# A change to a kernel

A Trainium2 kernel in raw Bass. Each change is traced through the code before it is run; then its result is given, and at the end why.

## The inputs

The reference program's inputs, by name, type and shape:

~~~text
x: float32 [1, 2048, 256]
ctx_1024: float32 [1, 1601, 256]
_lenS2: int32 [1]
L0_xattn_ln_g: float32 [256]
L0_xattn_ln_b: float32 [256]
L0_xattn_Wq: float32 [256, 1024]
L0_xattn_bq: float32 [1024]
L0_xattn_Wk: float32 [256, 1024]
L0_xattn_bk: float32 [1024]
L0_xattn_Wv: float32 [256, 1024]
L0_xattn_bv: float32 [1024]
L0_xattn_Wo: float32 [1024, 256]
L0_xattn_bo: float32 [256]
L0_ffn_gate_w: float32 [8, 256]
L0_ffn_w1: float32 [8, 512, 256]
L0_ffn_w2: float32 [8, 256, 512]
L0_ffn_w3: float32 [8, 512, 256]
~~~

## The kernel

This version passes the check below. Parts that the changes do not touch are left out, as marked.

~~~python
from contextlib import ExitStack
import concourse.bass as bass
from concourse import mybir
P = 128
F32 = mybir.dt.float32
BF16 = mybir.dt.bfloat16
I32 = mybir.dt.int32
U32 = mybir.dt.uint32
ALU = mybir.AluOpType
ACT = mybir.ActivationFunctionType
AX_X = mybir.AxisListType.X
S, D, H, HD = 2048, 256, 16, 64
L = 1601
E, FF = 8, 512
EPS = 1e-5
DT = D // P
KT = -(-L // P)
LP = KT * P
ST = S // P
PAIRS = H // 2
QC = 512
CH = S // QC
QT = QC // P
VW = 2 * HD + 1
# ... lines 25 to 29 left out
WC = 2 * DT * FF + FT * D
MT = (2 * S + E * (P - 1)) // P
KEY_TILES = (10, 11, 12, 13)
class Plan:
    def __init__(self, kt):
# ... lines 35 to 48 left out
        self.block_parts = QT * len(self.parts)
# ... lines 50 to 55 left out
    def parts_of(self, s):
# ... lines 57 to 59 left out
        ahead, at = (2, 0) if m == self.groups - 1 else (1, m + 1)
        return [(i + ahead, n // len(self.parts), n % len(self.parts)) for n in self.parts_at[at]]
# ... lines 62 to 75 left out
def for_key_count(engine, length, program):
    count = engine.value_load(length)
    def choose(plans):
# ... lines 79 to 81 left out
        with engine.If(count <= plans[0] * P):
# ... lines 83 to 86 left out
def need(eng, sem, index, per, count, least=0):
    if isinstance(index, int):
        if per * index + count > 0:
            eng.wait_ge(sem, per * index + count)
    else:
        assert per * least + count > 0
        eng.wait_ge(sem, index * per + count)
def hi_half(ap):
    return ap.bitcast(BF16)
def build(nc, x, ctx_in, length, g, b, w_pairs, b_pairs, bv_pairs, wo, bo, gate, w_exp, rope, keypos, consts, out):
    o_dram = nc.dram_tensor("attention_out", [S, H * HD], F32, kind="Internal").ap()
    x_slots = nc.dram_tensor("expert_inputs", [MT * P, 2 * D], BF16, kind="Internal").ap()
    y_slots = nc.dram_tensor("expert_outputs", [MT * P, D], F32, kind="Internal").ap()
    with ExitStack() as whole:
        def sem(name):
            return whole.enter_context(nc.semaphore(name))
        def maker(stack):
            def sb(name, shape, dt=F32):
                return stack.enter_context(nc.sbuf_tensor(name, shape, dt))
# ... lines 106 to 108 left out
        sb, _ = maker(whole)
        cst = sb("cst", [P, 2 * P + KT + E + E * E + ST + MT])
        zeroed = sem("slots_zeroed")
# ... lines 112 to 115 left out
        with ExitStack() as upto_attend:
# ... lines 117 to 123 left out
            invalid = sb("invalid", [P, LP], BF16)
            validc = sb("validc", [P, KT])
            prepare(nc, sem, maker, locals())
# ... lines 127 to 133 stand in the diff
    NT = KT + ST
    with ExitStack() as ctx:
        sb, pb = maker(ctx)
        zeros = sb("zeros", [P, 2 * D], BF16)
        Z = sb("Z", [P, NT, D])
        keyb = sb("keyb", [P, LP])
        valid = sb("valid", [P, LP])
        len_i = sb("len_i", [P, 1], I32)
# ... lines 142 to 170 left out
        with nc.Block() as block:
            @block.sync
            def _(sp):
                full = (L // P) * P
                sp.dma_start(Z[:, 0:L // P, :], ctx_in[0, 0:full, :].rearrange("(t p) d -> p t d", p=P)).then_inc(ctx_loaded, 16)
                sp.wait_ge(tail_clear, 1)
                sp.dma_start(Z[0:L - full, KT - 1, :], ctx_in[0, full:L, :]).then_inc(ctx_loaded, 16)
                sp.dma_start(Z[:, KT:NT, :], x[0].rearrange("(t p) d -> p t d", p=P)).then_inc(x_loaded, 16)
                sp.dma_start(ropeq[:], rope.rearrange("c p s -> p c s")).then_inc(rope_loaded, 16)
# ... lines 180 to 186 stand in the diff
                act.dma_start(len_i[:], length.partition_broadcast(P)).then_inc(small_loaded, 16)
                act.dma_start(gb[:, 0, :], g.rearrange("(c p) -> p c", p=P), allow_slow_non_contiguous=True).then_inc(small_loaded, 16)
                act.dma_start(gb[:, 1, :], b.rearrange("(c p) -> p c", p=P), allow_slow_non_contiguous=True).then_inc(small_loaded, 16)
                act.dma_start(keyb[:], keypos.partition_broadcast(P)).then_inc(small_loaded, 16)
                act.wait_ge(consts_made, 1)
                for r, (a, z) in enumerate(((0, NT), (KT, NT))):
# ... lines 193 to 195 left out
                for n, (hi, lo, d, t, k, at) in enumerate(turns):
# ... lines 197 to 204 left out
            def _(dve):
# ... lines 206 to 211 left out
                dve.tensor_scalar(valid[:], keyb[:], len_f[:, 0:1], None, ALU.is_lt).then_inc(valid_made, 1)
                dve.tensor_scalar(invalid[:], keyb[:], len_f[:, 0:1], None, ALU.is_ge)
                dve.tensor_scalar(validc[:], cst[:, P:P + KT], len_f[:, 0:1], None, ALU.is_lt)
                for r, (a, z) in enumerate(((0, NT), (KT, NT))):
# ... lines 216 to 230 left out
                    for t in range(a, z):
                        ins = dve.tensor_scalar(Z[:, t, :], Z[:, t, :], mv[:, r, t, 0:1], rstd[:, r, t:t + 1],
                                                ALU.subtract, ALU.mult)
                    ins.then_inc(normed, 1)
                for n, (hi, lo, d, t, k, at) in enumerate(turns):
                    dve.wait_ge(hi_made, n + 1)
                    dve.tensor_tensor(lo[:, d, t * P:(t + k) * P], T32[:, n % 2, 0:k * P],
                                      hi[:, d, t * P:(t + k) * P], ALU.subtract).then_inc(lo_made, 1)
            @block.gpsimd
            def _(pool):
                pool.memset(zeros[:], 0.0).then_inc(zeros_made, 1)
                pool.wait_ge(valid_made, 1)
                pool.wait_ge(rope_loaded, 16)
                for c in range(2):
                    pool.tensor_tensor(ropek[:, c, :], ropeq[:, c, 0:LP], valid[:], ALU.mult)
            @block.tensor
            def _(pe):
                pe.wait_ge(small_loaded, 80)
                pe.wait_ge(normed, 1)
                for n, (hi, lo, d, t, k, at) in enumerate(turns):
                    if at and turns[n - 1][5] == 0:
# ... lines 252 to 254 left out
                    for j in range(k):
                        ins = pe.transpose(tp[n % NB][:, j, :], Z[:, at + t + j, d * P:(d + 1) * P], ident)
                    ins.then_inc(turned, 1)
def attend(nc, sem, maker, have):
    XH, XL, CHI, CLO, ropeq, ropek, invalid, validc, ident_b = (have[k] for k in (
        "XH", "XL", "CHI", "CLO", "ropeq", "ropek", "invalid", "validc", "ident_b"))
    w_pairs, b_pairs, bv_pairs, o_dram = (have[k] for k in ("w_pairs", "b_pairs", "bv_pairs", "o_dram"))
    length = have["length"].unsqueeze(0)
    with ExitStack() as ctx:
        sb, pb = maker(ctx)
# ... lines 265 to 325 left out
        def body(program, loop_engine):
            with loop_engine.Fori(0, PAIRS - 1) as p:
                program(p, False)
            program(PAIRS - 1, True)
        with nc.Block() as block:
            @block.tensor
            def _(pe):
                def program(pl):
# ... lines 334 to 383 left out
                    def times_v(p, s):
# ... lines 385 to 394 left out
                        for j, (n, t) in enumerate(pl.tiles_of(s)):
                            hi = hi_half(prob[:, s % PRING, j, :])
                            for qt in range(QT):
                                at = (qt % 2) * VW
# ... lines 399 to 406 left out
                    def slot(p, s, last):
# ... lines 408 to 424 left out
                    pe.sem_inc(pv_done, PRING)
# ... lines 426 to 438 left out
            def _(act):
                def program(pl):
                    def load_weights(pair, least=0):
                        need(act, w_lo_made, pair, 1, 0, least)
                        act.dma_start(w32[:], w_pairs[bass.ds(pair, 1)].rearrange("a p k c n -> p (a k) c n")).then_inc(w_loaded, 16)
                        need(act, pj_read_act, pair, QK_UNITS, 0, least)
                        act.dma_start(bqk[:], b_pairs[bass.ds(pair, 1)].rearrange("a p k -> p (a k)")).then_inc(w_loaded, 16)
                        need(act, v_masked, pair, pl.v_units, 0, least)
                        act.dma_start(bvb[:], bv_pairs[bass.ds(pair, 1)].rearrange("a c -> (a c)").partition_broadcast(P)).then_inc(w_loaded, 16)
# ... lines 448 to 495 left out
                    def slot(p, s, last):
# ... lines 497 to 514 left out
                    act.sem_inc(exp_done, 2)
                    act.sem_inc(o_copied, 1)
# ... lines 517 to 526 left out
            def _(dve):
                def program(pl):
                    def cosines(pair, u, least=0):
# ... lines 530 to 532 left out
                        dve.tensor_tensor(by_cos[:, 0:n], q32[:, u % 2, 0:n], (ropeq, ropek)[kind][:, 0, cols], ALU.mult).then_inc(cos_done, 1)
                    def turn(pair, u, least=0):
                        kind, cols, n = pl.unit_block(u)
                        need(dve, cos_done, pair, QK_UNITS, u + 1, least)
                        need(dve, sin_done, pair, QK_UNITS, u + 1, least)
                        need(dve, qk_lo_made, pair, QK_UNITS, u - 1, least)
                        if kind == 0:
                            dve.tensor_tensor(turned[:, u % 2, 0:n], by_cos[:, 0:n], by_sin[:, 0:n], ALU.add).then_inc(turn_done, 1)
                            return
                        dve.tensor_tensor(turned_raw[:, 0:n], by_cos[:, 0:n], by_sin[:, 0:n], ALU.add).then_inc(raw_done, 1)
                        need(dve, raw_done, pair, 4, u - 4 + 1, least)
                        if u == 4:
                            dve.tensor_copy(key0[:], turned_raw[:, 0:1]).then_inc(key0_made, 1)
                            need(dve, key0_made, pair, 1, 1, least)
                        dve.scalar_tensor_tensor(out=turned[:, u % 2, 0:n], in0=invalid[:, cols], scalar=key0[:, 0:1],
                                                 in1=turned_raw[:, 0:n], op0=ALU.mult, op1=ALU.add).then_inc(turn_done, 1)
                    def v_mask(pair, v, least=0):
# ... lines 550 to 553 left out
                        dve.tensor_tensor(v32[:, 0:n, :], pj[:, 0:n * P].rearrange("p (t c) -> p t c", t=n),
                                          bvb[:].unsqueeze(1).to_broadcast([P, n, P]), ALU.add).then_inc(pj_read_dve, 1)
                        need(dve, pj_read_dve, pair, pl.v_units, v + 1, least)
                        dve.tensor_tensor(v32m[:, 0:n, :], v32[:, 0:n, :],
                                          validc[:, ts[0]:ts[-1] + 1].unsqueeze(2).to_broadcast([P, n, P]), ALU.mult).then_inc(v_masked, 1)
                    def v_lo(pair, v, least=0):
                        ts = pl.v_tiles(v)
                        need(dve, v_hi_made, pair, pl.v_units, v + 1, least)
                        for a in range(2):
                            ins = dve.tensor_tensor(next_v[:, a, ts[0]:ts[-1] + 1, 0:HD], v32m[:, 0:len(ts), a * HD:(a + 1) * HD],
# ... lines 564 to 576 left out
                    def max_column(p, b_):
                        need(dve, part_read, p, BLOCKS * pl.block_parts, pl.block_parts * (b_ + 1) + 1)
                        need(dve, row_ready, p, BLOCKS, b_)
                        dve.tensor_reduce(max_col[:], part_max[:, b_ % 2, :, 0:len(pl.parts)], AX_X, ALU.max).then_inc(col_made, 1)
                    def low(p, s):
                        g = pl.gsize[s % pl.groups]
                        need(dve, exp_done, p, BLOCKS * pl.kt, pl.tiles_of(s)[-1][0] + 1 + 2)
                        dve.tensor_tensor(prob_lo[:, s % PRING, 0:g, :], prob[:, s % PRING, 0:g, :],
                                          hi_half(prob[:, s % PRING, 0:g, :])[:, :, 1::2], ALU.subtract).then_inc(lo_dve, 1)
# ... lines 586 to 588 left out
                    def slot(p, s, last):
# ... lines 590 to 608 left out
                    dve.sem_inc(part_read, 1)
# ... lines 610 to 626 left out
            def _(pool):
                def program(pl):
                    def split_weights(pair, least=0):
                        need(pool, w_hi_made, pair, 1, 1, least)
                        pool.tensor_tensor(w_lo[:], w32[:], w_hi[:], ALU.subtract).then_inc(w_lo_made, 1)
                    def sines(pair, u, least=0):
# ... lines 633 to 635 left out
                        pool.tensor_tensor(by_sin[:, 0:n], q32s[:, u % 2, 0:n], (ropeq, ropek)[kind][:, 1, cols], ALU.mult).then_inc(sin_done, 1)
                    def qk_lo(pair, u, least=0):
                        kind, cols, n = pl.unit_block(u)
                        need(pool, qk_hi_made, pair, QK_UNITS, u + 1, least)
                        pool.tensor_tensor(next_lo[kind][:, cols], turned[:, u % 2, 0:n], next_hi[kind][:, cols],
                                          ALU.subtract).then_inc(qk_lo_made, 1)
                    def low(p, s):
                        g = pl.gsize[s % pl.groups]
                        need(pool, exp_done, p, BLOCKS * pl.kt, pl.tiles_of(s)[-1][0] + 1 + 2)
                        pool.tensor_tensor(prob_lo[:, s % PRING, 0:g, :], prob[:, s % PRING, 0:g, :],
                                           hi_half(prob[:, s % PRING, 0:g, :])[:, :, 1::2], ALU.subtract).then_inc(lo_pool, 1)
# ... lines 647 to 651 left out
                    def output(p, i):
                        need(pool, rden_made, p, BLOCKS, i + 1)
                        pool.tensor_tensor(o_sum[:], o_raw[:, i % 2, :, 0:HD], o_raw[:, i % 2, :, HD:2 * HD], ALU.add).then_inc(o_summed, 1)
                        need(pool, o_summed, p, BLOCKS, i + 1)
                        need(pool, o_stored[i % 2], p, 16 * BLOCKS // 2, 16 * (i // 2 + 1))
                        pool.tensor_tensor(o_out[:, i % 2, :, :], o_sum[:], rden[:, i % 2, :].unsqueeze(2).to_broadcast([P, QT, HD]),
                                           ALU.mult).then_inc(o_made, 1)
                    def slot(p, s, last):
# ... lines 660 to 673 left out
                    pool.sem_inc(o_made, 2)
# ... lines 675 to 682 left out
            def _(sp):
                def program(pl):
# ... lines 685 to 697 left out
                    def load_k(pair, a):
                        need(sp, qk_lo_made, pair, QK_UNITS, 8, 0 if isinstance(pair, int) else 1)
# ... lines 700 to 704 left out
                    def load_v(pair, a):
                        need(sp, v_lo_made, pair, pl.v_units, pl.v_units, 0 if isinstance(pair, int) else 1)
                        sp.dma_start(VV[a][:, 0:pl.kt, :], next_v[:, a, 0:pl.kt, :]).then_inc(v_loaded[a], 16)
                    def store(p, i):
# ... lines 709 to 711 left out
                        sp.dma_start(rows[:, :, bass.ds(p * P + a * HD, HD)], o_out[:, i % 2, :, :]).then_inc(o_stored[i % 2], 16)
                    def pair(p, last):
                        for s in range(LAG, BLOCKS * pl.groups + LAG):
                            if s % pl.groups == 1 and s > pl.groups:
                                store(p, s // pl.groups - 1)
                            if last:
# ... lines 718 to 727 left out
                        if not last:
# ... lines 729 to 731 left out
                    for i in range(2):
                        sp.sem_inc(o_stored[i], 16)
# ... lines 734 to 740 left out
                    body(pair, sp)
                    for i in range(2):
                        sp.wait_ge(o_stored[i], 16 + 16 * PAIRS * BLOCKS // 2)
                for_key_count(sp, length, program)
def experts(nc, sem, maker, have):
    x, wo, bo, gate, w_exp, o_dram, out = (have[k] for k in ("x", "wo", "bo", "gate", "w_exp", "o_dram", "out"))
    ident, ident_b, eps_col, rank8, cst, x_slots, y_slots, zeroed = (have[k] for k in (
        "ident", "ident_b", "eps_col", "rank8", "cst", "x_slots", "y_slots", "zeroed"))
    with ExitStack() as both:
        sb, _ = maker(both)
        x1 = sb("x1", [P, ST, D])
        yrows = sb("yrows", [P, ST, 2 * D], BF16)
# ... lines 753 to 757 left out
def project_out(nc, sem, maker, have):
    x, wo, bo, gate, o_dram, ident, eps_col, x1, yrows, logits = (have[k] for k in (
        "x", "wo", "bo", "gate", "o_dram", "ident", "eps_col", "x1", "yrows", "logits"))
    w_exp, we_hi, we_lo = (have[k] for k in ("w_exp", "we_hi", "we_lo"))
    HALF = WC // 2
    J = H * HD // P
    with ExitStack() as ctx:
        sb, pb = maker(ctx)
# ... lines 766 to 768 left out
        wo32 = sb("wo32", [P, J, D])
        wo_hi = sb("wo_hi", [P, J, D], BF16)
        wo_lo = sb("wo_lo", [P, J, D], BF16)
        bob = sb("bob", [P, D])
# ... lines 773 to 777 left out
        normed = sb("normed2", [P, 2, D])
# ... lines 779 to 792 left out
            "yt_ready", "yf_made", "y_hi_made", "y_lo_made", "gp_ready", "gp_read"))
        we_loaded = [sem("we_loaded0"), sem("we_loaded1")]
# ... lines 795 to 801 stand in the diff
                sp.dma_start(wo32[:], wo.rearrange("(j p) d -> p j d", p=P)).then_inc(wo_loaded, 16)
                for t in range(ST):
# ... lines 804 to 807 left out
            def _(act):
                act.dma_start(x1[:], x[0].rearrange("(t p) d -> p t d", p=P)).then_inc(in_loaded, 16)
# ... lines 810 to 816 left out
                for step in range(STEPS):
                    t = step
                    if t < ST:
                        act.wait_ge(ot_ready, t + 1)
# ... lines 821 to 831 stand in the diff
                            act.wait_ge(gp_ready, t - 1)
                        act.activation(YF[:, t % 2, :, :], yt[:, 0:DT, :], ACT.Copy).then_inc(yf_made, 1)
                        act.activation(yrows[:, t, 0:D], normed[:, t % 2, :], ACT.Copy).then_inc(y_hi_made, 1)
                    n = step
# ... lines 836 to 843 left out
            def _(pool):
                pool.wait_ge(wo_hi_made, 1)
                pool.tensor_tensor(wo_lo[:], wo32[:], wo_hi[:], ALU.subtract).then_inc(wo_lo_made, 1)
                pool.wait_ge(in_loaded, 48)
                pool.tensor_tensor(x1[:], x1[:], bob[:].unsqueeze(1).to_broadcast([P, ST, D]), ALU.add).then_inc(bias_added, 1)
                for step in range(STEPS):
                    n = step
# ... lines 851 to 857 stand in the diff
            @block.vector
            def _(dve):
                for step in range(STEPS):
                    t = step
                    if t < ST:
# ... lines 863 to 869 stand in the diff
                        dve.wait_ge(wp_ready, t + 1)
                        dve.tensor_tensor(x1[:, t, :], wp[t % 2][:, 0:D], x1[:, t, :], ALU.add).then_inc(x1_made, 1)
                        dve.wait_ge(x1_made, t + 1)
# ... lines 873 to 879 stand in the diff
                        dve.wait_ge(rs_made, t + 1)
                        if t >= 2:
                            dve.wait_ge(yt_ready, t - 1)
# ... lines 883 to 889 stand in the diff
            @block.tensor
            def _(pe):
                for step in range(STEPS):
                    t = step
# ... lines 894 to 900 left out
                    t = step - 1
                    if 0 <= t < ST:
# ... lines 903 to 906 left out
                            pe.wait_ge(x1_made, t - 1)
                        steps = [(z, w, j) for j in range(J) for z, w in ((OH, wo_hi), (OH, wo_lo), (OL, wo_hi))]
# ... lines 909 to 915 stand in the diff
                            pe.wait_ge(yf_made, t)
# ... lines 917 to 923 stand in the diff
                            pe.wait_ge(gp_read, t)
                        for d in range(DT):
                            ins = pe.matmul(gp[:, 0:E], YF[:, t % 2, d, :], gate_sb[:, d, :], start=d == 0, stop=d == DT - 1)
                        ins.then_inc(gp_ready, 1)
def mixture(nc, sem, maker, have):
    out, x1, yrows, we_hi, we_lo, logits = (have[k] for k in ("out", "x1", "yrows", "we_hi", "we_lo", "logits"))
    cst, rank8, ident_b, x_slots, y_slots, zeroed = (have[k] for k in ("cst", "rank8", "ident_b", "x_slots", "y_slots", "zeroed"))
    at = P + KT + E
    rows_before = cst[:, at:at + P]
    experts_before = cst[:, at + P:at + P + E * E]
    multiples = cst[:, at + P + E * E:at + P + E * E + ST]
    tile_numbers = cst[:, at + P + E * E + ST:at + P + E * E + ST + MT]
# ... lines 936 to 942 stand in the diff
        pick = [sb(f"pick{i}", [P, ST, E]) for i in range(2)]
        top = sb("top", [P, 4, ST])
        ew = sb("ew", [P, 4, ST])
# ... lines 946 to 948 left out
        count = sb("count", [P, E])
        filled = sb("filled", [P, E, ST])
# ... lines 951 to 961 stand in the diff
        hid = sb("hid", [P, 2, FF])
# ... lines 963 to 969 stand in the diff
        pht = [pb(f"pht{i}", [P, 2, FT, P], BF16) for i in range(2)]
        py = [pb(f"py{i}", [P, 512]) for i in range(2)]
# ... lines 972 to 978 stand in the diff
        silu_made = sem("silu_made")
        hid_made = sem("hid_made")
        hid_lo_made = sem("hid_lo_made")
        ht_ready = sem("ht_ready")
        ht_hi_made, ht_lo_made = sem("ht_hi_made"), sem("ht_lo_made")
# ... lines 984 to 990 stand in the diff
            with engine.Fori(0, TURNS) as q:
                program(q, range(1, TURN + 1), False)
            program(TURNS, range(1, MT - TURNS * TURN), True)
# ... lines 994 to 1001 stand in the diff
                    sp.dma_start(y_slots[bass.ds((q * TURN + i) * P, P), :], y_out[:, i % 2, :]).then_inc(y_stored[i % 2], 16)
                def turn(q, tiles_, last):
                    for j in tiles_:
                        if not last or j + 2 < tiles_.stop:
                            load(j + 2, q)
# ... lines 1007 to 1020 stand in the diff
            @block.scalar
            def _(act):
                def silu(i, q=0):
                    need(act, up1_ready, q, TURN, i + 1)
                    need(act, hid_made, q, TURN, i)
                    act.activation(act_s[:, i % 2, :], p1[:], ACT.Silu).then_inc(silu_made, 1)
                def results(i, q=0):
                    need(act, ht_ready, q, TURN, i + 1)
                    need(act, down_ready, q, TURN, i + 1)
                    act.activation(hT[:, i % 2, 0, :, :], pht[0][:, 0, :, :], ACT.Copy).then_inc(ht_hi_made, 1)
                    need(act, down_ready, q, TURN, i + 1 + 2)
                    need(act, y_stored[i % 2], q, 8 * TURN, 16 * (i // 2) + 16)
                    act.activation(y_out[:, i % 2, :], py[i % 2][:, 0:D], ACT.Copy).then_inc(y_made, 1)
                def turn(q, tiles_, last):
                    for j in tiles_:
                        silu(j, q)
                        results(j - 1, q)
                act.sem_inc(y_made, 2)
                act.sem_inc(ht_hi_made, 1)
                act.wait_ge(routed, 1)
                act.activation(ew[:, 0, :], top[:, 2, :], ACT.Exp).then_inc(exp_made, 1)
                silu(0)
                body(turn, act)
# ... lines 1044 to 1074 stand in the diff
                def then(ins):
                    chain[0] += 1
                    ins.then_inc(picked, 1)
                    dve.wait_ge(picked, chain[0])
                def choose():
                    ranks = rank8.unsqueeze(1).to_broadcast([P, ST, E])
                    left = logits
                    for k in range(2):
                        def wide(row):
                            return top[:, row, :].unsqueeze(2).to_broadcast([P, ST, E])
                        then(dve.tensor_reduce(top[:, k, :], left[:], AX_X, ALU.max))
                        then(dve.tensor_tensor(g8[0][:], left[:], wide(k), ALU.is_ge))
                        then(dve.tensor_tensor(g8[1][:], g8[0][:], ranks, ALU.mult))
                        then(dve.tensor_reduce(top[:, 3, :], g8[1][:], AX_X, ALU.max))
                        then(dve.tensor_tensor(pick[k][:], g8[1][:], wide(3), ALU.is_equal))
                        if k == 0:
                            then(dve.scalar_tensor_tensor(out=g8[2][:], in0=pick[0][:], scalar=-3e38, in1=logits[:],
                                                          op0=ALU.mult, op1=ALU.add))
                            left = g8[2]
                    dve.tensor_tensor(chosen[:], pick[0][:], pick[1][:], ALU.add).then_inc(chosen_made, 1)
                    dve.tensor_tensor(top[:, 2, :], top[:, 1, :], top[:, 0, :], ALU.subtract).then_inc(routed, 1)
                def place():
                    dve.wait_ge(counted, 1)
                    then(dve.tensor_copy(count[:], py[0][:, 0:E]))
                    then(dve.tensor_tensor(filled[:], count[:].unsqueeze(2).to_broadcast([P, E, ST]),
                                           multiples.unsqueeze(1).to_broadcast([P, E, ST]), ALU.is_gt))
                    then(dve.tensor_reduce(tiles[:, 0, :], filled[:], AX_X, ALU.add))
                    then(dve.tensor_tensor(tri[:], tiles[:, 0, :].unsqueeze(1).to_broadcast([P, E, E]),
                                           experts_before.rearrange("p (a b) -> p a b", b=E), ALU.mult))
                    then(dve.tensor_reduce(tiles[:, 1, :], tri[:], AX_X, ALU.add))
                    then(dve.tensor_scalar(tiles[:, 3, :], tiles[:, 1, :], float(P), None, ALU.mult))
                    then(dve.tensor_tensor(slot_of[:], pc[:, 0:ST * E].rearrange("p (t e) -> p t e", e=E),
                                           tiles[:, 3, :].unsqueeze(1).to_broadcast([P, ST, E]), ALU.add))
# ... lines 1108 to 1125 stand in the diff
                def hidden(i, q=0):
# ... lines 1127 to 1132 stand in the diff
                    dve.tensor_copy(hT[:, i % 2, 1, :, :], pht[1][:, 0, :, :]).then_inc(ht_lo_made, 1)
                def turn(q, tiles_, last):
                    for j in tiles_:
                        turn_low(j - 1, q)
# ... lines 1137 to 1142 stand in the diff
                dve.memset(ones_b[:], 1.0)
                choose()
                place()
                weights()
# ... lines 1147 to 1163 stand in the diff
                    need(pe, x_tile[i % 2], q, 8 * TURN, 16 * (i // 2 + 1))
                    need(pe, xt_made, q, TURN, i)
                    for h in range(2):
                        for d in range(DT):
                            ins = pe.transpose(pxt[:, h, d, :], x_in[:, i % 2, (h * DT + d) * P:(h * DT + d + 1) * P], ident_b[:])
                    ins.then_inc(xt_ready, 1)
                def up(expert, which, i, q=0):
                    need(pe, xt_made, q, TURN, i + 1)
                    if which == 0:
                        need(pe, silu_made, q, TURN, i)
                    else:
                        need(pe, hid_made, q, TURN, i + 1)
                    steps = [(h, w, d) for d in range(DT) for h, w in ((0, we_hi), (0, we_lo), (1, we_hi))]
                    for n, (h, w, d) in enumerate(steps):
                        at = which * W3 + d * FF
                        ins = pe.matmul((p1, p3)[which][:], xT[:, i % 2, h, d, :],
                                        w[:, bass.ds(expert, 1), at:at + FF].rearrange("p a c -> p (a c)"),
                                        start=n == 0, stop=n == len(steps) - 1)
                    ins.then_inc((up1_ready, up3_ready)[which], 1)
                def turn_hidden(i, q=0):
                    need(pe, hid_lo_made, q, TURN, i + 1)
                    need(pe, ht_hi_made, q, TURN, i + 1)
                    need(pe, ht_lo_made, q, TURN, i + 1)
                    for f in range(FT):
                        pe.transpose(pht[0][:, 0, f, :], hi_half(hid[:, i % 2, :])[:, 2 * f * P + 1:2 * (f + 1) * P:2], ident_b[:])
                    for f in range(FT):
                        ins = pe.transpose(pht[1][:, 0, f, :], hid_lo[:, i % 2, f * P:(f + 1) * P], ident_b[:])
                    ins.then_inc(ht_ready, 1)
                def down(expert, i, q=0):
                    need(pe, ht_hi_made, q, TURN, i + 1 + 1)
                    need(pe, ht_lo_made, q, TURN, i + 1 + 1)
                    need(pe, y_made, q, TURN, i + 1)
                    for f in range(FT):
                        for n, (h, w) in enumerate(((0, we_hi), (0, we_lo), (1, we_hi))):
                            at = W2 + f * D
                            ins = pe.matmul(py[i % 2][:, 0:D], hT[:, i % 2, h, f, :],
                                            w[:, bass.ds(expert, 1), at:at + D].rearrange("p a c -> p (a c)"),
                                            start=f == 0 and n == 0, stop=f == FT - 1 and n == 2)
                    ins.then_inc(down_ready, 1)
                def turn(q, tiles_, last):
                    def owner_of(j):
                        return pe.value_load(owner[0:1, bass.ds(q * TURN + j, 1)], min_val=0, max_val=E - 1)
                    before, mine = owner_of(0), owner_of(1)
                    for j in tiles_:
                        up(mine, 0, j, q)
                        turn_hidden(j - 1, q)
                        up(mine, 1, j, q)
                        if not last or j + 1 < tiles_.stop:
                            turn_x(j + 1, q)
                        down(before, j - 1, q)
                        if j + 1 < tiles_.stop:
                            before, mine = mine, owner_of(j + 1)
                pe.sem_inc(down_ready, 2)
                pe.wait_ge(chosen_made, 1)
                pe.matmul(pc[:, 0:ST * E], before_b[:], chosen[:].rearrange("p t e -> p (t e)"), start=True, stop=False)
                for t in range(ST - 1):
                    pe.matmul(pc[:, (t + 1) * E:ST * E], ones_b[:], chosen[:, t:t + 1, :].to_broadcast([P, ST - 1 - t, E]),
# ... lines 1221 to 1224 left out
                pe.wait_ge(owner_made, 1)
                first = pe.value_load(owner[0:1, 0:1], min_val=0, max_val=E - 1)
# ... lines 1227 to 1230 left out
                body(turn, pe)
                turn_hidden(MT - 1)
                down(pe.value_load(owner[0:1, MT - 1:MT], min_val=0, max_val=E - 1), MT - 1)
# ... lines 1234 to 1276 left out
~~~

## The check

Each version is built for the chip and then run in the instruction-level simulator with its race detector on. The run must end, and the outputs must be finite and agree with the reference within bounds. A version can fail by a data race, a semaphore race, a deadlock, NaN or inf, wrong values, a read of memory that it has not written, or a refusal by the build. The simulator fills memory that was never written with NaN and refuses most reads of bytes that still belong to an earlier tile. The race detector takes semaphore waits and drains, with what follows from them, as order. Queue order serves between TensorE's matmuls and transposes, except in the row-tile case below; on another engine it does not order a compute instruction's write after an earlier compute instruction's read, whatever the distance. It also counts as data races, when nothing orders them, two engines on one PSUM bank and 32-partition quadrant, reads included; two matmuls from different row tiles of one tiling mode into one bank and quadrant; and two Pool instructions in which different Q7 cores both read or both write the same 16 partitions, the cores being counted from each operand's start partition. A wait on an engine's compute instruction covers its earlier compute instructions. Most reads of SBUF or PSUM bytes last written under another tensor's name are refused, padding included.

## Change 1, to the kernel above

~~~diff
--- before.py
+++ after.py
@@ -127,7 +127,7 @@
             attend(nc, sem, maker, locals())
         experts(nc, sem, maker, locals())
 def prepare(nc, sem, maker, have):
-    x, ctx_in, length, g, b, x_slots, zeroed = (have[k] for k in ("x", "ctx_in", "length", "g", "b", "x_slots", "zeroed"))
+    x, ctx_in, length, g, b, x_slots, y_slots, zeroed = (have[k] for k in ("x", "ctx_in", "length", "g", "b", "x_slots", "y_slots", "zeroed"))
     rope, keypos, consts, cst = (have[k] for k in ("rope", "keypos", "consts", "cst"))
     XH, XL, CHI, CLO, ropeq, ropek, invalid, validc, ident_b, eps_col, ident = (have[k] for k in (
         "XH", "XL", "CHI", "CLO", "ropeq", "ropek", "invalid", "validc", "ident_b", "eps_col", "ident"))
@@ -180,7 +180,9 @@
                 sp.wait_ge(zeros_made, 1)
                 sp.dma_start(x_slots.rearrange("(t p) c -> p t c", p=P),
                              zeros[:].unsqueeze(1).to_broadcast([P, MT, 2 * D])).then_inc(zeroed, 16)
-                sp.wait_ge(zeroed, 16)
+                sp.dma_start(y_slots.rearrange("(t p) c -> p t c", p=P),
+                             zeros[:].bitcast(F32).unsqueeze(1).to_broadcast([P, MT, D])).then_inc(zeroed, 16)
+                sp.wait_ge(zeroed, 32)
             @block.scalar
             def _(act):
                 act.dma_start(cst[:], consts).then_inc(small_loaded, 16)
@@ -795,7 +797,7 @@
         we_hi_made, we_lo_made = sem("we_hi_made"), sem("we_lo_made")
         def half(w, n):
             return w[:, n // 2, (n % 2) * HALF:(n % 2 + 1) * HALF]
-        STEPS = ST + 4
+        STEPS = ST + 5
         with nc.Block() as block:
             @block.sync
             def _(sp):
@@ -821,11 +823,11 @@
                         if t >= 2:
                             act.wait_ge(wp_ready, t - 1)
                         act.activation(OH[:, t % 2, :, :], ot[t % 2][:].rearrange("p b k c -> p (b k) c"), ACT.Copy).then_inc(oh_made, 1)
-                    t = step - 1
+                    t = step - 2
                     if 0 <= t < ST:
                         act.wait_ge(mv_made, t + 1)
                         act.activation(std[:, t % 2:t % 2 + 1], mv[:, t % 2, 1:2], ACT.Sqrt, bias=eps_col[:]).then_inc(sd_made, 1)
-                    t = step - 3
+                    t = step - 4
                     if 0 <= t < ST:
                         act.wait_ge(yt_ready, t + 1)
                         if t >= 2:
@@ -851,7 +853,7 @@
                     if n < 2 * E:
                         pool.wait_ge(we_hi_made, n + 1)
                         pool.tensor_tensor(half(we_lo, n), we32[:, n % 2, :], half(we_hi, n), ALU.subtract).then_inc(we_lo_made, 1)
-                    t = step - 3
+                    t = step - 4
                     if 0 <= t < ST:
                         pool.wait_ge(y_hi_made, t + 1)
                         pool.tensor_tensor(yrows[:, t, D:2 * D], normed[:, t % 2, :], yrows[:, t, 0:D], ALU.subtract).then_inc(y_lo_made, 1)
@@ -863,7 +865,7 @@
                         dve.wait_ge(oh_made, t + 1)
                         dve.tensor_tensor(OL[:, t % 2, :, :], ot[t % 2][:].rearrange("p b k c -> p (b k) c"), OH[:, t % 2, :, :],
                                           ALU.subtract).then_inc(ol_made, 1)
-                    t = step - 1
+                    t = step - 2
                     if 0 <= t < ST:
                         if t == 0:
                             dve.wait_ge(bias_added, 1)
@@ -873,7 +875,7 @@
                         dve.bn_stats(stats[:, t % 2, :], x1[:, t, :]).then_inc(st_made, 1)
                         dve.wait_ge(st_made, t + 1)
                         dve.bn_aggr(mv[:, t % 2, :], stats[:, t % 2, :]).then_inc(mv_made, 1)
-                    t = step - 2
+                    t = step - 3
                     if 0 <= t < ST:
                         dve.wait_ge(sd_made, t + 1)
                         dve.reciprocal(rstd[:, t % 2:t % 2 + 1], std[:, t % 2:t % 2 + 1]).then_inc(rs_made, 1)
@@ -883,7 +885,7 @@
                             dve.wait_ge(y_lo_made, t - 1)
                         dve.tensor_scalar(normed[:, t % 2, :], x1[:, t, :], mv[:, t % 2, 0:1], rstd[:, t % 2:t % 2 + 1],
                                           ALU.subtract, ALU.mult).then_inc(nm_made, 1)
-                    t = step - 4
+                    t = step - 5
                     if 0 <= t < ST:
                         dve.wait_ge(gp_ready, t + 1)
                         dve.tensor_copy(logits[:, t, :], gp[:, 0:E]).then_inc(gp_read, 1)
@@ -909,7 +911,7 @@
                         for n, (z, w, j) in enumerate(steps):
                             ins = pe.matmul(wp[t % 2][:, 0:D], z[:, t % 2, j, :], w[:, j, :], start=n == 0, stop=n == len(steps) - 1)
                         ins.then_inc(wp_ready, 1)
-                    t = step - 3
+                    t = step - 4
                     if 0 <= t < ST:
                         pe.wait_ge(nm_made, t + 1)
                         if t >= 1:
@@ -917,7 +919,7 @@
                         for d in range(DT):
                             ins = pe.transpose(yt[:, d, :], normed[:, t % 2, d * P:(d + 1) * P], ident)
                         ins.then_inc(yt_ready, 1)
-                    t = step - 4
+                    t = step - 5
                     if 0 <= t < ST:
                         pe.wait_ge(yf_made, t + 1)
                         if t >= 1:
@@ -936,7 +938,6 @@
     W3, W2 = DT * FF, 2 * DT * FF
     TURN = 6
     TURNS = (MT - 2) // TURN
-    GT = 2
     with ExitStack() as ctx:
         sb, pb = maker(ctx)
         g8 = [sb(f"g8_{i}", [P, ST, E]) for i in range(3)]
@@ -951,11 +952,19 @@
         tiles = sb("tiles", [P, 4, E])
         tri = sb("tri", [P, E, E])
         slot_of = sb("slot_of", [P, ST, E])
-        slot_f = sb("slot_f", [P, 2, ST])
+        slot_f = sb("slot_f", [P, 4, ST])
         slot = sb("slot", [P, 2, ST], U32)
+        first_low = sb("first_low", [P, 2, ST])
+        ew_part = sb("ew_part", [P, 4, ST])
+        ew_by = sb("ew_by", [P, 2, ST])
         ended = sb("ended", [1, MT, E])
         owner_f = sb("owner_f", [1, 2, MT])
         owner = sb("owner", [1, MT], I32)
+        scatter_f = sb("scatter_f", [1, 2, MT])
+        scatters = sb("scatters", [1, MT], I32)
+        below_f = sb("below_f", [1, 2, MT])
+        stores_f = sb("stores_f", [1, 2, 4])
+        stores = sb("stores", [1, 4], I32)
         x_in = sb("x_in", [P, 2, 2 * D], BF16)
         xT = sb("xT", [P, 2, 2, DT, P], BF16)
         act_s = sb("act_s", [P, 2, FF])
@@ -963,7 +972,8 @@
         hid_lo = sb("hid_lo", [P, 2, FF], BF16)
         hT = sb("hT", [P, 2, 2, FT, P], BF16)
         y_out = sb("y_out", [P, 2, D])
-        picked_y = sb("picked_y", [P, 2, 2 * GT, D])
+        y_low = yrows[:].rearrange("p t c -> p (t c)").bitcast(F32).rearrange("p (t d) -> p t d", d=D)
+        y_high = sb("y_high", [P, ST, D])
         p1 = pb("p1", [P, FF])
         p3 = pb("p3", [P, FF])
         pxt = pb("pxt", [P, 2, DT, P], BF16)
@@ -972,7 +982,9 @@
         pc = pb("pc", [P, 512])
         routed, picked, exp_made, chosen_made, counted, slots_made, owner_made = (sem(n) for n in (
             "routed", "picked", "exp_made", "chosen_made", "counted", "slots_made", "owner_made"))
-        scattered = sem("scattered")
+        scattered_low, scattered_high = sem("scattered_low"), sem("scattered_high")
+        rows_placed = sem("rows_placed")
+        load_turn = sem("load_turn")
         x_tile = [sem("x_tile0"), sem("x_tile1")]
         xt_ready, xt_made = sem("xt_ready"), sem("xt_made")
         up1_ready, up3_ready = sem("up1_ready"), sem("up3_ready")
@@ -984,7 +996,9 @@
         down_ready = sem("down_ready")
         y_made = sem("y_made")
         y_stored = [sem("y_stored0"), sem("y_stored1")]
-        gathered = [sem(f"gathered{i}") for i in range(2)]
+        low_gathered = sem("low_gathered")
+        high_gathered = [sem(f"high_gathered{c}") for c in range(CH)]
+        stores_seen = sem("stores_seen")
         weighted = sem("weighted")
         stored = sem("stored")
         def body(program, engine):
@@ -994,8 +1008,11 @@
         with nc.Block() as block:
             @block.sync
             def _(sp):
-                def load(i, q=0, least=0):
-                    need(sp, xt_ready, q, TURN, i - 1, least)
+                def load(i, q=0):
+                    if not isinstance(q, int) or i >= 2:
+                        need(sp, xt_ready, q, TURN, i - 1)
+                    sp.sem_inc(load_turn, 1)
+                    sp.wait_ge(rows_placed, sp.value_load(scatters[0:1, bass.ds(q * TURN + i, 1)], min_val=1, max_val=2))
                     sp.dma_start(x_in[:, i % 2, :], x_slots[bass.ds((q * TURN + i) * P, P), :]).then_inc(x_tile[i % 2], 16)
                 def store(i, q=0):
                     need(sp, y_made, q, TURN, i + 1 + 2)
@@ -1007,14 +1024,15 @@
                         store(j - 1, q)
                 for i in range(2):
                     sp.sem_inc(y_stored[i], 16)
-                sp.wait_ge(scattered, 16 * 2 * ST)
+                sp.wait_ge(owner_made, 1)
+                sp.wait_ge(scattered_low, 16 * ST)
                 load(0)
                 load(1)
                 load(2)
                 body(turn, sp)
                 store(MT - 1)
                 for c in range(CH):
-                    sp.wait_ge(weighted, 2 * QT * (c + 1))
+                    sp.wait_ge(weighted, ST + QT * (c + 1))
                     sp.dma_start(out[0, c * QC:(c + 1) * QC, :].rearrange("(t p) d -> p t d", p=P),
                                  x1[:, c * QT:(c + 1) * QT, :]).then_inc(stored, 16)
                 sp.wait_ge(stored, 16 * CH)
@@ -1044,31 +1062,32 @@
                 results(MT - 1)
             @block.gpsimd
             def _(pool):
-                def low(i, q=0):
-                    need(pool, hid_made, q, TURN, i + 1 + 1)
-                    pool.tensor_tensor(hid_lo[:, i % 2, :], hid[:, i % 2, :], hi_half(hid[:, i % 2, :])[:, 1::2],
-                                       ALU.subtract).then_inc(hid_lo_made, 1)
-                def turn(q, tiles_, last):
-                    for j in tiles_:
-                        low(j, q)
-                pool.wait_ge(zeroed, 16)
+                def gather(into, k, t, done):
+                    pool.indirect_dma_start(into[:, t, :], None, y_slots,
+                                            bass.IndirectOffsetOnAxis(slot[:, k, t:t + 1], 0)).then_inc(done, 16)
+                def wait_stores(k):
+                    for i in range(2):
+                        at = 2 * k + i
+                        count = pool.value_load(stores[0:1, at:at + 1], min_val=16, max_val=16 * MT)
+                        pool.wait_ge(y_stored[i], count)
+                        pool.sem_inc(stores_seen, 1)
+                pool.sem_inc(rows_placed, 1)
+                pool.wait_ge(zeroed, 32)
                 pool.wait_ge(slots_made, 1)
+                for k in range(2):
+                    for t in range(ST):
+                        pool.indirect_dma_start(x_slots, bass.IndirectOffsetOnAxis(slot[:, k, t:t + 1], 0),
+                                                yrows[:, t, :], None).then_inc((scattered_low, scattered_high)[k], 16)
+                pool.wait_ge(scattered_high, 16 * ST)
+                pool.sem_inc(rows_placed, 1)
+                pool.wait_ge(owner_made, 1)
+                pool.wait_ge(scattered_low, 16 * ST)
+                wait_stores(0)
                 for t in range(ST):
-                    for k in range(2):
-                        pool.indirect_dma_start(x_slots, bass.IndirectOffsetOnAxis(slot[:, k, t:t + 1], 0),
-                                                yrows[:, t, :], None).then_inc(scattered, 16)
-                low(0)
-                body(turn, pool)
-                for i in range(2):
-                    pool.wait_ge(y_stored[i], 16 + 16 * ((MT + 1 - i) // 2))
-                for n in range(ST // GT):
-                    if n >= 2:
-                        pool.wait_ge(weighted, 2 * GT * (n - 1))
-                    for t in range(GT):
-                        for k in range(2):
-                            pool.indirect_dma_start(picked_y[:, n % 2, 2 * t + k, :], None, y_slots,
-                                                    bass.IndirectOffsetOnAxis(slot[:, k, n * GT + t:n * GT + t + 1], 0)
-                                                    ).then_inc(gathered[n % 2], 16)
+                    gather(y_low, 0, t, low_gathered)
+                wait_stores(1)
+                for t in range(ST):
+                    gather(y_high, 1, t, high_gathered[t // QT])
             @block.vector
             def _(dve):
                 chain = [0]
@@ -1108,18 +1127,37 @@
                     for k in range(2):
                         then(dve.tensor_tensor(g8[k][:], slot_of[:], pick[k][:], ALU.mult))
                         then(dve.tensor_reduce(slot_f[:, k, :], g8[k][:], AX_X, ALU.add))
-                    dve.tensor_copy(slot[:], slot_f[:]).then_inc(slots_made, 1)
+                    then(dve.tensor_tensor(slot_f[:, 2, :], slot_f[:, 0, :], slot_f[:, 1, :], ALU.min))
+                    then(dve.tensor_tensor(slot_f[:, 3, :], slot_f[:, 0, :], slot_f[:, 1, :], ALU.max))
+                    dve.tensor_copy(slot[:], slot_f[:, 2:4, :]).then_inc(slots_made, 1)
                     then(dve.tensor_tensor(tiles[:, 2, :], tiles[:, 1, :], tiles[:, 0, :], ALU.add))
                     then(dve.tensor_tensor(ended[:], tile_numbers[0:1, :].unsqueeze(2).to_broadcast([1, MT, E]),
                                            tiles[0:1, 2, :].unsqueeze(1).to_broadcast([1, MT, E]), ALU.is_ge))
                     then(dve.tensor_reduce(owner_f[:, 0, :], ended[:], AX_X, ALU.add))
                     then(dve.tensor_scalar(owner_f[:, 1, :], owner_f[:, 0, :], float(E - 1), None, ALU.min))
-                    dve.tensor_copy(owner[:], owner_f[:, 1, :]).then_inc(owner_made, 1)
+                    then(dve.tensor_copy(owner[:], owner_f[:, 1, :]))
+                    then(dve.tensor_scalar(scatter_f[:, 0, :], tile_numbers[0:1, :], tiles[0:1, 2, 0:1], None, ALU.is_ge))
+                    then(dve.tensor_scalar(scatter_f[:, 1, :], scatter_f[:, 0, :], 1.0, None, ALU.add))
+                    then(dve.tensor_copy(scatters[:], scatter_f[:, 1, :]))
+                    for k in range(2):
+                        then(dve.tensor_scalar(below_f[:, k, :], tile_numbers[0:1, :], tiles[0:1, 2, E - 2 + k:E - 1 + k], None,
+                                               ALU.is_lt))
+                        for i in range(2):
+                            at = 2 * k + i
+                            then(dve.tensor_reduce(stores_f[:, 0, at:at + 1], below_f[:, k, i::2], AX_X, ALU.add))
+                    then(dve.tensor_scalar(stores_f[:, 1, :], stores_f[:, 0, :], 16.0, 16.0, ALU.mult, ALU.add))
+                    dve.tensor_copy(stores[:], stores_f[:, 1, :]).then_inc(owner_made, 1)
                 def weights():
                     dve.wait_ge(exp_made, 1)
                     then(dve.tensor_scalar(ew[:, 1, :], ew[:, 0, :], 1.0, None, ALU.add))
                     then(dve.reciprocal(ew[:, 2, :], ew[:, 1, :]))
                     then(dve.tensor_tensor(ew[:, 3, :], ew[:, 0, :], ew[:, 2, :], ALU.mult))
+                    then(dve.tensor_tensor(first_low[:, 0, :], slot_f[:, 0, :], slot_f[:, 1, :], ALU.is_lt))
+                    then(dve.tensor_tensor(first_low[:, 1, :], slot_f[:, 0, :], slot_f[:, 1, :], ALU.is_gt))
+                    for k in range(2):
+                        for m in range(2):
+                            then(dve.tensor_tensor(ew_part[:, 2 * k + m, :], ew[:, 2 + m, :], first_low[:, (k + m) % 2, :], ALU.mult))
+                        then(dve.tensor_tensor(ew_by[:, k, :], ew_part[:, 2 * k, :], ew_part[:, 2 * k + 1, :], ALU.add))
                 def turn_x(i, q=0):
                     need(dve, xt_ready, q, TURN, i + 1)
                     dve.tensor_copy(xT[:, i % 2, :, :, :], pxt[:]).then_inc(xt_made, 1)
@@ -1127,6 +1165,10 @@
                     need(dve, silu_made, q, TURN, i + 1)
                     need(dve, up3_ready, q, TURN, i + 1)
                     dve.tensor_tensor(hid[:, i % 2, :], act_s[:, i % 2, :], p3[:], ALU.mult).then_inc(hid_made, 1)
+                def low(i, q=0):
+                    need(dve, hid_made, q, TURN, i + 1 + 1)
+                    dve.tensor_tensor(hid_lo[:, i % 2, :], hid[:, i % 2, :], hi_half(hid[:, i % 2, :])[:, 1::2],
+                                      ALU.subtract).then_inc(hid_lo_made, 1)
                 def turn_low(i, q=0):
                     need(dve, ht_ready, q, TURN, i + 1)
                     need(dve, down_ready, q, TURN, i + 1)
@@ -1137,6 +1179,7 @@
                         hidden(j, q)
                         if not last or j + 1 < tiles_.stop:
                             turn_x(j + 1, q)
+                        low(j, q)
                 dve.sem_inc(hid_made, 1)
                 dve.sem_inc(ht_lo_made, 1)
                 dve.tensor_copy(before_b[:], rows_before)
@@ -1147,17 +1190,18 @@
                 turn_x(0)
                 hidden(0)
                 turn_x(1)
+                low(0)
                 body(turn, dve)
                 turn_low(MT - 1)
-                for t in range(ST):
-                    n = t // GT
-                    dve.wait_ge(gathered[n % 2], 16 * 2 * GT * (n // 2 + 1))
-                    for k in range(2):
+                dve.wait_ge(low_gathered, 16 * ST)
+                for k, y in enumerate((y_low, y_high)):
+                    for t in range(ST):
                         if k == 1:
-                            dve.wait_ge(weighted, 2 * t + 1)
-                        dve.scalar_tensor_tensor(out=x1[:, t, :], in0=picked_y[:, n % 2, 2 * (t % GT) + k, :],
-                                                 scalar=ew[:, 2 + k, t:t + 1], in1=x1[:, t, :],
-                                                 op0=ALU.mult, op1=ALU.add).then_inc(weighted, 1)
+                            dve.wait_ge(weighted, t + 1)
+                            if t % QT == 0:
+                                dve.wait_ge(high_gathered[t // QT], 16 * QT)
+                        dve.scalar_tensor_tensor(out=x1[:, t, :], in0=y[:, t, :], scalar=ew_by[:, k, t:t + 1],
+                                                 in1=x1[:, t, :], op0=ALU.mult, op1=ALU.add).then_inc(weighted, 1)
             @block.tensor
             def _(pe):
                 def turn_x(i, q=0):
~~~

### Trace

1. Hunks, in order.
- `prepare` takes `y_slots`. A second zeroing DMA fills it from `zeros` viewed as F32, and the `zeroed` wait goes from 16 to 32.
- `project_out`: `STEPS` becomes `ST + 5`. The x1/bn_stats stage and the std stage go to step-2, the reciprocal/normed stage to step-3, the yt/YF/y_lo stages to step-4, and gp/logits to step-5.
- `mixture` buffers: `slot_f` has four rows. New are `first_low`, `ew_part`, `ew_by`, `scatter_f`, `scatters`, `below_f`, `stores_f`, `stores` and `y_high`. `y_low` is a view of `yrows`, and `picked_y` goes.
- Semaphores: `scattered` splits into low and high. `rows_placed`, `load_turn`, `low_gathered`, four `high_gathered` and `stores_seen` are added.
- SP: each load waits on a register value from `scatters`, and the output waits use `ST + QT * (c + 1)`.
- Pool: `low` leaves. The scatters run low then high, and the gathers wait on counts from `stores`.
- DVE: min/max slots, the counts, the reordered weights, `low`, and a new combine.

2. Zeroing. `zeros` is [P, 512] bf16, so the F32 view is [P, 256] = [P, D], which matches `[P, MT, D]`. MT = (4096 + 1016)//128 = 39. Both DMAs add 16, and SP waits for 32, the full sum. Pool's `wait_ge(zeroed, 32)` agrees. The name reaches `prepare` through `locals()` in `build`.

3. Does the pipeline shift deadlock? At step s, ACT does OH(s), std(s-2), YF(s-4). DVE does OL(s), x1(s-2), normed(s-3), logits(s-5). PE does wp(s-1), yt(s-4), gp(s-5).
- s = 2: DVE x1(0) needs wp(0), which PE issued at step 1. ACT std(0) needs `mv_made` 1 from DVE step 2, which needs OH(2), earlier on ACT.
- s = 10: PE wp(9) waits `x1_made` 8, which is x1(7) at DVE step 9. yt(6) needs normed(6) from DVE step 9. gp(5) needs YF(5) from ACT step 9.
- s = 20: logits(15) is the last, and range(21) includes it.
No cycle appears.

4. Are the two-deep rings still ordered? `mv[t % 2]` is rewritten by bn_aggr(t) at DVE step t+2, and normed(t-2) read it at step t+1. Queue order does not serve there, but `dve.wait_ge(x1_made, t + 1)` waits on a later DVE instruction and so covers that read. `rstd` is rewritten after `sd_made` t+1, which follows ACT's wait for bn_aggr(t), later than normed(t-2). `normed` is reused after `yt_ready` t-1 and `y_lo_made` t-1. `YF` is reused after `gp_ready` t-1. These relations hold.

5. Space. `y_high` adds 16384 B, `picked_y` returned 8192 B, and the small tensors add about 1.5 KB. `we_hi` and `we_lo` hold 98304 B, `x1` and `yrows` 32768 B, and the mixture's buffers roughly 45 KB. The sum lies well under 208 KiB.

6. Slots. Rows 2 and 3 of `slot_f` are the min and max, each through `then`, and `slot` copies rows 2:4. Every expert's slots form an ascending region, so the low slot belongs to the lower-numbered chosen expert, at most E-2 = 6. `tiles[:, 2, 6]` bounds the low rows and `tiles[:, 2, 7]` bounds the high ones, exactly the columns `E - 2 + k`.

7. Counts. `below_f[:, k, i::2]` has 20 or 19 elements, and `stores` = 16 + 16n. The offset matches SP's initial `sem_inc(y_stored[i], 16)`. The maximum is 336, inside 16 * 39 = 624. Can several stores in flight share the semaphore and meet the count early? ACT's results(i) waits `y_stored[i % 2]` for 16 * (i // 2) + 16 before rewriting `y_out`, and store(i) follows `y_made`. One store per parity is therefore in flight, and the partial DMA increments cannot mix.

8. Loads. `scatters` is 1 for tiles below `tiles[:, 2, 0]`, else 2. Expert 0's tiles can hold no high slot, since a higher slot needs a lower expert. SP waits `scattered_low` 256, the full count, before load(0), so those tiles are complete. The others wait for the second `rows_placed`, which Pool posts after `scattered_high` 256. Indices: at q = 5, j = 6, load(8) reads 38, and the last turn range(1, 3) loads nothing. For load(0) and load(1) the skipped `need` would have had count -1 or 0. `scatters` is written and awaited on DVE before `owner_made`, which SP awaits.

9. `load_turn` and `stores_seen` are only incremented, and no printed line waits on them.

10. `y_low` over `yrows`. Both are 16384 B per partition, under the same tensor name. In `mixture` the readers of the old bytes are the 32 scatters. Pool waits on both full counts before the first gather, so the overwrite is ordered.

11. `low` on DVE. Turn j runs turn_low(j-1), hidden(j), turn_x(j+1), low(j). PE needs low(j) at turn_hidden(j), in its turn j+1. turn_x(j+1) needs only PE's transposes of turn j, issued before that. First trip: low(0) follows turn_x(1). Last: low(38) comes before turn_low(38). `hid_lo[:, j % 2]` was read by turn_hidden(j-2), and turn_low(j-1) awaited a later `ht_ready`. low(j-2)'s read of `hid` is covered because turn_hidden(j-1) waited `hid_lo_made`. No bank is touched.

12. Weights. `first_low` rows are first<second and first>second. For k = 0 the sum is ew2*row0 + ew3*row1, and for k = 1 it is ew2*row1 + ew3*row0. Both are right. The pointer scalars are F32 [P, 1].

13. Combine. DVE waits `low_gathered` 256. For k = 1, t = 0 it waits `weighted` 1 and `high_gathered[0]` 64 = 4 * 16. Group 3 serves t = 12 to 15. SP's c = 3 waits 16 + 16 = 32, the total. Each wait takes a full count.

14. Overlap in DRAM. High scatters can write `x_slots` while expert 0's tiles load, and low gathers can read `y_slots` while later tiles are stored. By steps 6 to 8 the real rows are disjoint. Would a detector that takes an indirect DMA as touching the whole tensor object? The zeroing of `y_slots` hints at a whole-tensor check for initialised bytes, since every row actually gathered is already stored. The Trainium skill does not say how such accesses are checked. By actual rows there is no conflict.

15. Weighing. No printed line gives a cycle, a wrong count or an unordered overlap of real bytes. The riskiest new access is the low gather from `y_slots` during later stores. `pool.wait_ge(y_stored[i], count)` closes it, with the count bounded by expert 6's end. The remaining risk is a data race reported for the indirect accesses of step 14. The forecast is a pass.

Verdict before the run: it passes the check (chance of passing: 70 in 100).

### Result

The version passed the check.

## Why change 1 passed

A near version failed with a semaphore race:

~~~text
SemaphoreRace: SP (I-24313) waits for semaphore $196 scattered >= 256, which can be met by Pool (I-24684) (incremented it to 16), Pool (I-24687) (incremented it to 32), Pool (I-24690) (incremented it to 48), Pool (I-24693) (incremented it to 64), Pool (I-24696) (incremented it to 80), Pool (I-24699) (incremented it to 96), Pool (I-24702) (incremented it to 112), Pool (I-24705) (incremented it to 128), Pool (I-24708) (incremented it to 144), Pool (I-24711) (incremented it to 160), Pool (I-24714) (incremented it to 176), Pool (I-24717) (incremented it to 192), Pool (I-24720) (incremented it to 208), Pool (I-24723) (incremented it to 224), Pool (I-24726) (incremented it to 240), Pool (I-24729)  [cut]
~~~

From that version to this one (the hunks that bear on the fault; 2 others are left out):

~~~diff
--- before.py
+++ after.py
@@ -981,5 +983,6 @@
         routed, picked, exp_made, chosen_made, counted, slots_made, owner_made = (sem(n) for n in (
             "routed", "picked", "exp_made", "chosen_made", "counted", "slots_made", "owner_made"))
-        scattered = sem("scattered")
+        scattered_low, scattered_high = sem("scattered_low"), sem("scattered_high")
+        rows_placed = sem("rows_placed")
         load_turn = sem("load_turn")
         x_tile = [sem("x_tile0"), sem("x_tile1")]
@@ -1010,5 +1013,5 @@
                         need(sp, xt_ready, q, TURN, i - 1)
                     sp.sem_inc(load_turn, 1)
-                    sp.wait_ge(scattered, sp.value_load(scatters[0:1, bass.ds(q * TURN + i, 1)], min_val=1, max_val=32 * ST))
+                    sp.wait_ge(rows_placed, sp.value_load(scatters[0:1, bass.ds(q * TURN + i, 1)], min_val=1, max_val=2))
                     sp.dma_start(x_in[:, i % 2, :], x_slots[bass.ds((q * TURN + i) * P, P), :]).then_inc(x_tile[i % 2], 16)
                 def store(i, q=0):
@@ -1023,4 +1026,5 @@
                     sp.sem_inc(y_stored[i], 16)
                 sp.wait_ge(owner_made, 1)
+                sp.wait_ge(scattered_low, 16 * ST)
                 load(0)
                 load(1)
@@ -1068,12 +1072,15 @@
                         pool.wait_ge(y_stored[i], count)
                         pool.sem_inc(stores_seen, 1)
-                pool.wait_ge(zeroed, 16)
+                pool.sem_inc(rows_placed, 1)
+                pool.wait_ge(zeroed, 32)
                 pool.wait_ge(slots_made, 1)
                 for k in range(2):
                     for t in range(ST):
                         pool.indirect_dma_start(x_slots, bass.IndirectOffsetOnAxis(slot[:, k, t:t + 1], 0),
-                                                yrows[:, t, :], None).then_inc(scattered, 16)
+                                                yrows[:, t, :], None).then_inc((scattered_low, scattered_high)[k], 16)
+                pool.wait_ge(scattered_high, 16 * ST)
+                pool.sem_inc(rows_placed, 1)
                 pool.wait_ge(owner_made, 1)
-                pool.wait_ge(scattered, 16 * 2 * ST)
+                pool.wait_ge(scattered_low, 16 * ST)
                 wait_stores(0)
                 for t in range(ST):
@@ -1131,5 +1138,5 @@
                     then(dve.tensor_copy(owner[:], owner_f[:, 1, :]))
                     then(dve.tensor_scalar(scatter_f[:, 0, :], tile_numbers[0:1, :], tiles[0:1, 2, 0:1], None, ALU.is_ge))
-                    then(dve.tensor_scalar(scatter_f[:, 1, :], scatter_f[:, 0, :], 16.0 * ST, 16.0 * ST, ALU.mult, ALU.add))
+                    then(dve.tensor_scalar(scatter_f[:, 1, :], scatter_f[:, 0, :], 1.0, None, ALU.add))
                     then(dve.tensor_copy(scatters[:], scatter_f[:, 1, :]))
                     for k in range(2):
~~~

The easiest place to break was the early load of expert 0's tiles, which starts before the high scatters finish. All 32 scatters are issued without a wait between them. In the near version they shared `scattered`, and `load` waited for a value from `scatters`: 256 for expert 0's tiles, 512 for the rest. The message names SP's wait for `scattered >= 256`, which is the one in `load`, the only wait on `scattered` in SP's code, and lists many Pool increments that can meet it; it is cut. Increments of high scatters can fill the 256 while a low scatter is still landing, so a load could read rows not yet written (not run on a chip).

The rule comes from the message, and the DMA skill page agrees: DMAs in flight together must not share a semaphore when a wait is for less than their total.

Here `(scattered_low, scattered_high)[k]` gives each set its own count, and `sp.wait_ge(scattered_low, 16 * ST)` is the complete 256 of its semaphore. Later tiles wait for `rows_placed` 2, raised only after `pool.wait_ge(scattered_high, 16 * ST)`. The kernel before the change was safe because `sp.wait_ge(scattered, 16 * 2 * ST)` took the whole 512. The y_slots zeroing is also new since the near version.

The trace in hindsight. The forecast was right. Step 8 decided it: it takes 256 on `scattered_low` as a full count and `rows_placed` as the gate for the other tiles. Step 10 uses the same two totals before the first gather, and step 7 shows one store in flight per parity.

Step 13 is false in "Each wait takes a full count". It holds for `low_gathered` (256) and `high_gathered` (64), but SP waits for `weighted` at 20, 24 and 28 of 32 before its last wait at 32, and DVE at 1 to 16. Those partial waits are on increments of one engine's compute instructions.

The pass settles step 14's doubt for the checker: no race was reported for the overlapping indirect accesses. Its reading of the `y_slots` zeroing as a hint at a whole-tensor check remains a guess.

To carry over. When a kernel starts work after only part of a batch of DMAs in flight, check that each partial wait is the complete total of a semaphore used by that part alone, or that every other increment of the semaphore is ordered after the wait or after the increments it counts. Otherwise a threshold below the total of a shared semaphore can be met by the other part's increments.
